# A change to a kernel

A Trainium2 kernel in raw Bass for eight cores. Each change is traced through the code before it is run; then its result is given, and at the end why.

## The inputs

From the reference program:

~~~python
kernel_name = 'mk_prb_d1_jaxref_2048_a9c745'
~~~

The reference program's inputs, by name, type and shape, before any split over the cores:

~~~text
L0_attn_x: float32 [2, 8192, 2048]
L0_attn_Wq: float32 [2048, 2048]
L0_attn_bq: float32 [2048]
L0_attn_Wk: float32 [2048, 512]
L0_attn_bk: float32 [512]
L0_attn_Wv: float32 [2048, 512]
L0_attn_bv: float32 [512]
L0_attn_Wo: float32 [2048, 2048]
L0_attn_bo: float32 [2048]
L0_ffn_wq_gate: int32 [5632, 2048]
L0_ffn_s_gate: float32 [5632]
L0_ffn_wq_up: int32 [5632, 2048]
L0_ffn_s_up: float32 [5632]
L0_ffn_wq_down: int32 [2048, 5632]
L0_ffn_s_down: float32 [2048]
~~~

## The kernel

This version passes the check below. Parts that the changes do not touch are left out, as marked.

~~~python
import contextlib
import math
import numpy as np
import concourse.bass as bass
import concourse.mybir as mybir
from concourse.bass_utils import run_bass_kernel_spmd
F32 = mybir.dt.float32
BF16 = mybir.dt.bfloat16
I32 = mybir.dt.int32
U8 = mybir.dt.uint8
AF = mybir.ActivationFunctionType
ALU = mybir.AluOpType
AX = mybir.AxisListType
T = 8192
D = 2048
OWN = 2048
HID = 5632
NCH = 16
NHT = 44
EXPS = 1.0 / math.sqrt(128.0)
LN_EPS = 1e-5
# ... lines 22 to 42 stand in the diff
    qsin_in = nc.dram_tensor("qsin", [128, OWN], F32, kind="ExternalInput").ap()
# ... lines 44 to 54 stand in the diff
        return nc.alloc_sbuf_tensor_at(name, shape, dt, offset=off).ap()
    BASE = 16896
    A0, B0_, C0, F0 = BASE, BASE + 94208, BASE + 126976, BASE + 159744
    FP = F0
    def fp_(name, shape, dt, nbytes):
        nonlocal FP
        ap = at(name, FP, shape, dt)
        FP += (nbytes + 31) & ~31
        return ap
    masks = fp_("masks_s", [128, 512], F32, 2048)
    bvb = fp_("bvb", [128, 512], F32, 2048)
    bqs = fp_("bqs", [128, 16], F32, 64)
    bks = fp_("bks", [128, 4], F32, 16)
    sgs = fp_("sgs", [128, 44], F32, 176)
    sus = fp_("sus", [128, 44], F32, 176)
    eps_c = fp_("eps_c", [128, 1], F32, 4)
    cb_c = fp_("cb_c", [1, 1], F32, 4)
    mk2 = fp_("mk2", [1, 4], F32, 16)
# ... lines 73 to 89 stand in the diff
    s3c = [fp_(f"s3c{i}", [128, 1], F32, 4) for i in range(2)]
    s4c = [fp_(f"s4c{i}", [128, 1], F32, 4) for i in range(2)]
    mcell = [fp_(f"mcell{i}", [128, 1], F32, 4) for i in range(2)]
    vcell = [fp_(f"vcell{i}", [128, 1], F32, 4) for i in range(2)]
    tcell = [fp_(f"tcell{i}", [128, 1], F32, 4) for i in range(2)]
    rcell = [fp_(f"rcell{i}", [128, 1], F32, 4) for i in range(2)]
    FP = (FP + 63) & ~63
    FL = FP
    assert FL - F0 <= 13312, FL - F0
# ... lines 99 to 109 left out
    wkv_f = at("wkv_f", FL + 16384, [128, 1024], F32)
    rp_a = at("rp_a", FL + 20480, [128, 512], F32)
    rp_b = at("rp_b", FL + 22528, [128, 512], F32)
    rp_c = at("rp_c", FL + 24576, [128, 512], F32)
    tbl = [at(f"tbl{i}", FL + 26624 + 4096 * i, [128, 1024], F32) for i in range(2)]
    sqst = at("sqst", FL + 34816, [128, 1024], F32)
    guT = at("guT", A0, [128, 44 * 1024], BF16)
    gu3 = guT.rearrange("p (a c) -> p a c", a=44)
    xnf = at("xnf", B0_, [128, 16 * 1024], BF16)
# ... lines 119 to 134 stand in the diff
    fstg = [at(f"fstg{i}", A0 + 69888 + 2048 * i, [128, 1024], BF16) for i in range(2)]
    attb = at("attb", A0 + 73984, [128, 8 * 128], BF16)
    sqa = at("sqa", A0 + 76032, [128, 512], BF16)
    xnq = at("xnq", A0 + 77056, [128, 16 * 512], BF16)
    xnq3 = xnq.rearrange("p (a c) -> p a c", a=16)
    qt = at("qt", B0_, [128, 8 * OWN], BF16)
    wqb8 = at("wqb8", C0, [128, 16 * 1024], BF16)
    wqb83 = wqb8.rearrange("p (a c) -> p a c", a=16)
    featT2 = at("featT2", C0, [128, 8 * OWN], BF16)
    f23 = featT2.rearrange("p (a c) -> p a c", a=8)
    ra_a = at("ra_a", FL, [128, 512], F32)
    ra_b = at("ra_b", FL + 2048, [128, 512], F32)
    ra_c = at("ra_c", FL + 4096, [128, 512], F32)
    qrope = at("qrope", FL + 6144, [128, 2 * OWN], F32)
# ... lines 149 to 163 stand in the diff
    AVF = [P[:, o:o + 129] for o in AVOFF]
    with contextlib.ExitStack() as stack:
        def sem(name):
            return stack.enter_context(nc.semaphore(name))
        s_const = sem("const_ld")
# ... lines 169 to 194 left out
        s_km = sem("k_norm_max")
        s_kmax = sem("k_running_max")
# ... lines 197 to 208 stand in the diff
        s_gc = sem("g_cast")
        s_uc = sem("u_cast")
        s_dc = sem("d_cast")
# ... lines 212 to 221 stand in the diff
        s_vh = sem("vh_ld")
# ... lines 223 to 245 left out
        s_att = sem("att_scaled")
# ... lines 247 to 253 stand in the diff
        s_xy_ld = [sem("xy_ld0"), sem("xy_ld1")]
        s_o = sem("o_mm")
# ... lines 256 to 263 stand in the diff
            S_BASE.append(S_BASE[-1] + 16 * qch_ + 16)
        def wait_kv_stage(e):
# ... lines 266 to 270 left out
            e.wait_ge(s_v_st[1], 512)
# ... lines 272 to 280 stand in the diff
                e.wait_ge(s_f_st[0], 256)
# ... lines 282 to 288 stand in the diff
            e.dma_start(out=sel_f[:], in_=sel_in[:, :]).then_inc(s_const, 16)
            e.dma_start(out=masks[:], in_=masks_in[:, :]).then_inc(s_const, 16)
            e.dma_start(out=bqs[:], in_=bq_t[:, :]).then_inc(s_const, 16)
            e.dma_start(out=bks[:], in_=bk_t[:, :]).then_inc(s_const, 16)
# ... lines 293 to 298 stand in the diff
                e.dma_start(out=wkv_f[:, 0:512], in_=wk3[dt]).then_inc(s_wkv_ld, 16)
                e.dma_start(out=wkv_f[:, 512:1024], in_=wv3[dt]).then_inc(s_wkv_ld, 16)
            for r in range(NCH):
# ... lines 302 to 308 left out
                for j in range(4 * r, 4 * r + 4):
                    if j >= 2:
                        e.wait_ge(s_xn, j - 1)
                        e.wait_ge(s_sq, 4 * (j - 1))
# ... lines 313 to 319 stand in the diff
                e.dma_start(out=xnf3[:, :, :],
                            in_=xo_pv[:, :, F * 1024:(F + 1) * 1024]).then_inc(s_xnf, 16)
                for ht in range(NHT):
                    n, pp = F * NHT + ht, ht % 2
                    if n >= 2:
                        e.wait_ge(s_gc, n - 1)
                    e.dma_start(out=wg8[pp][:], in_=wg_d[:, ht]).then_inc(s_g_ld[pp], 16)
# ... lines 327 to 337 stand in the diff
                else:
                    wait_attn(e, 0)
                for gl in range(2):
                    e.dma_start(out=kth[:, gl * T:(gl + 1) * T],
                                in_=kt_scr[2 * H + gl][:, :]).then_inc(s_kv, 16)
                if H == 0:
                    e.dma_start(out=qrope[:, 0:OWN], in_=qcos_in[:, :]).then_inc(s_kv, 16)
                    e.dma_start(out=qrope[:, OWN:2 * OWN], in_=qsin_in[:, :]).then_inc(s_kv, 16)
                for dt in range(16):
                    if dt >= 2:
                        e.wait_ge(s_wqc, 16 * H + dt - 1)
                    e.dma_start(out=wqf[:, (dt % 2) * 1024:(dt % 2) * 1024 + 1024],
                                in_=wq[dt * 128:(dt + 1) * 128, H * 1024:(H + 1) * 1024]
                                ).then_inc(s_wq_ld[dt % 2], 16)
                for qch in range(4):
                    if qch:
                        e.wait_ge(s_q, 32 * H + 8 * qch)
# ... lines 355 to 383 stand in the diff
                e.wait_ge(s_selev, 4 * (r + 1))
# ... lines 385 to 390 left out
                e.wait_ge(s_vev, 4 * (r + 1))
# ... lines 392 to 403 stand in the diff
                    wait_ffn(e)
# ... lines 405 to 416 left out
                                        ).then_inc(s_f_st[pr % 2], 16)
# ... lines 418 to 439 stand in the diff
            e.memset(vst[0][:], 0.0)
# ... lines 441 to 450 left out
            for r in range(NCH):
                rb = r % 2
                for jj in range(4):
# ... lines 454 to 467 left out
                    e.tensor_tensor(out=s3c[ib][:], in0=s3c[ib][:], in1=s4c[ib][:],
                                    op=ALU.add).then_inc(s_ln1, 1)
                    e.wait_ge(s_ln1, j + 1)
                    e.tensor_tensor(out=s2c[ib][:], in0=s2c[ib][:], in1=s3c[ib][:], op=ALU.add)
                    e.tensor_tensor(out=tcell[ib][:], in0=mcell[ib][:], in1=s1c[ib][:],
                                    op=ALU.mult).then_inc(s_ln2, 1)
                    e.wait_ge(s_ln2, j + 1)
                    e.tensor_tensor(out=vcell[ib][:], in0=s2c[ib][:], in1=tcell[ib][:],
                                    op=ALU.subtract).then_inc(s_var, 1)
# ... lines 477 to 479 left out
                    e.tensor_scalar(out=xnb[ib][:], in0=xb[ib][:], scalar1=mcell[ib][:],
                                    scalar2=rcell[ib][:], op0=ALU.subtract,
                                    op1=ALU.mult).then_inc(s_xn, 1)
# ... lines 483 to 496 left out
                for g in range(4):
# ... lines 498 to 501 left out
                    e.tensor_scalar(out=rp_a[:], in0=BK[2 + g % 2], scalar1=bks[:, g:g + 1],
                                    scalar2=None, op0=ALU.add).then_inc(s_kb, 1)
# ... lines 504 to 510 left out
                    e.tensor_tensor(out=rp_b[:], in0=rp_b[:], in1=tbl[rb][:, 512:1024],
                                    op=ALU.mult).then_inc(s_kr1, 1)
                    e.wait_ge(s_kr1, i + 1)
                    e.tensor_tensor(out=ktst[g % 2][:], in0=rp_c[:], in1=rp_b[:],
                                    op=ALU.add).then_inc(s_kt, 1)
                    e.wait_ge(s_kt, i + 1)
                    e.tensor_tensor(out=sqk[:], in0=ktst[g % 2][:], in1=ktst[g % 2][:],
                                    op=ALU.mult).then_inc(s_sqk, 1)
                    e.wait_ge(s_kn, i + 1)
                    e.reduce_max(out=tn[0:1, 0:1], in_=ROW, axis=AX.X).then_inc(s_km, 1)
# ... lines 521 to 523 left out
                for t4 in range(4):
# ... lines 525 to 527 left out
                    for g in range(4):
                        o = g * 516 + t4 * 129
                        vev = e.tensor_tensor(out=vst[rb][:, o:o + 128],
                                              in0=BK[4 + t4 % 2][:, g * 128:(g + 1) * 128],
# ... lines 532 to 584 stand in the diff
                else:
# ... lines 586 to 591 left out
                for qch in range(4):
                    for hl in range(8):
# ... lines 594 to 598 left out
                        e.tensor_scalar(out=ra_a[:], in0=BK[hl % 2], scalar1=bqs[:, h:h + 1],
                                        scalar2=None, op0=ALU.add).then_inc(s_qb, 1)
# ... lines 601 to 605 left out
                        e.tensor_tensor(out=ra_b[:], in0=ra_b[:],
                                        in1=qrope[:, OWN + qch * 512: OWN + (qch + 1) * 512],
                                        op=ALU.mult).then_inc(s_qr1, 1)
                        e.wait_ge(s_qr1, i + 1)
                        qs = qt[:, hl * OWN + qch * 512: hl * OWN + (qch + 1) * 512]
                        e.tensor_tensor(out=qs, in0=ra_c[:], in1=ra_b[:],
                                        op=ALU.add).then_inc(s_qk, 1)
                        e.wait_ge(s_qk, i + 1)
                        e.tensor_tensor(out=sqa[:], in0=qs, in1=qs,
                                        op=ALU.mult).then_inc(s_sqq, 1)
# ... lines 616 to 618 left out
                        if hl % 2 == 1:
# ... lines 620 to 625 left out
                            e.tensor_tensor(out=tn[0:1, 2:3], in0=tn[0:1, 2:3],
                                            in1=mk2[0:1, kg:kg + 1],
                                            op=ALU.mult).then_inc(s_c2, 1)
# ... lines 629 to 633 left out
                            e.tensor_copy(out=ccol[:, ci:ci + 1],
                                          in_=P[:, 3584:3585]).then_inc(s_cc, 1)
                for u in range(16 * H, 16 * H + 16):
# ... lines 637 to 661 left out
                    for hh in range(2):
                        hl = 2 * pr + hh
                        e.wait_ge(s_ft, 2 * u + hh + 1)
                        if H == 0:
                            if hh == 0 and u >= 2:
                                e.wait_ge(s_f_st[pr % 2], 32 * (u // 2))
                            e.tensor_copy(out=fstg[pr % 2][:, hh * 512:(hh + 1) * 512],
                                          in_=P[:, 3584:4096]).then_inc(s_fev, 1)
                        else:
# ... lines 671 to 698 stand in the diff
                    ib = j % 2
# ... lines 700 to 708 left out
                    e.activation(out=rcell[ib][:], in_=vcell[ib][:], func=AF.Ln, bias=eps_c[:],
                                 scale=1.0 / D).then_inc(s_lnv, 1)
                    e.wait_ge(s_lnv, j + 1)
                    e.activation(out=rcell[ib][:], in_=rcell[ib][:], func=AF.Exp,
                                 scale=-0.5).then_inc(s_rstd, 1)
                for i in range(4 * r, 4 * r + 4):
                    e.wait_ge(s_kb, i + 1)
                    e.copy(out=rp_b[0:64, :], in_=rp_a[64:128, :])
                    e.copy(out=rp_b[64:128, :], in_=rp_a[0:64, :]).then_inc(s_krot, 1)
            wait_kv_stage(e)
            for F in range(2):
# ... lines 720 to 738 stand in the diff
                else:
                    wait_attn(e, 0)
                for i in range(32 * H, 32 * H + 32):
                    e.wait_ge(s_qb, i + 1)
                    e.copy(out=ra_b[0:64, :], in_=ra_a[64:128, :])
                    e.copy(out=ra_b[64:128, :], in_=ra_a[0:64, :]).then_inc(s_qrot, 1)
# ... lines 745 to 777 left out
        def tensor_program(e):
            for r in range(NCH):
# ... lines 780 to 813 left out
                for t4 in range(4):
                    if 4 * r + t4 >= 2:
                        e.wait_ge(s_vev, 4 * r + t4 - 1)
                    for dt in range(16):
                        vmm = e.matmul(out=BK[4 + t4 % 2],
# ... lines 819 to 821 left out
                    vmm.then_inc(s_v, 1)
# ... lines 823 to 877 stand in the diff
                    wait_ffn(e)
# ... lines 879 to 923 left out
                for u in range(16 * H, 16 * H + 16):
# ... lines 925 to 947 left out
                    for hh in range(2):
# ... lines 949 to 951 left out
                        for k in range(4):
                            sl = hh * 4 + k
                            ftm = e.matmul(out=P[:, 3584 + k * 128: 3584 + (k + 1) * 128],
                                           lhsT=attb[:, sl * 128:(sl + 1) * 128],
                                           rhs=ident_bf[:], start=(k == 0), stop=(k == 3))
                        ftm.then_inc(s_ft, 1)
# ... lines 958 to 975 stand in the diff
        blk.gpsimd(gpsimd_program)
# ... lines 977 to 981 left out
def _rope_tables(positions):
# ... lines 983 to 986 left out
    kcos = np.ascontiguousarray(np.concatenate([cos, cos], axis=0).astype(np.float32))
    ksin = np.ascontiguousarray(np.concatenate([-sin, sin], axis=0).astype(np.float32))
    return kcos, ksin
def host_inmaps(L0_attn_x, L0_attn_Wq, L0_attn_bq, L0_attn_Wk, L0_attn_bk,
# ... lines 991 to 994 left out
    wq = np.ascontiguousarray(np.asarray(L0_attn_Wq, dtype=np.float32))
    wk = np.ascontiguousarray(np.asarray(L0_attn_Wk, dtype=np.float32))
    wv = np.ascontiguousarray(np.asarray(L0_attn_Wv, dtype=np.float32))
    wo = np.ascontiguousarray(np.asarray(L0_attn_Wo, dtype=np.float32))
# ... lines 999 to 1001 left out
    bo = np.asarray(L0_attn_bo, dtype=np.float32)
    wg = np.asarray(L0_ffn_wq_gate, dtype=np.int32)
    wu = np.asarray(L0_ffn_wq_up, dtype=np.int32)
    wd = np.asarray(L0_ffn_wq_down, dtype=np.int32)
    sg = np.asarray(L0_ffn_s_gate, dtype=np.float32)
    su = np.asarray(L0_ffn_s_up, dtype=np.float32)
    sd = np.asarray(L0_ffn_s_down, dtype=np.float32)
    wgH = np.ascontiguousarray(
        wg.astype(np.uint8).reshape(44, 128, 16, 128).transpose(3, 0, 2, 1))
# ... lines 1011 to 1024 stand in the diff
    for cid in range(8):
        b, c = cid // 4, cid % 4
        qcos, qsin = _rope_tables(4 * np.arange(OWN) + c)
# ... lines 1028 to 1030 left out
        for dblk in range(4):
            mask[:, dblk * 128:(dblk + 1) * 128] = np.where(
                128 * dblk + kp <= 4 * jq + c, 0.0, -1e9).astype(np.float32)
        sel = np.zeros((128, 32), dtype=np.float32)
# ... lines 1035 to 1044 stand in the diff
def kernel(**inputs):
    in_maps = host_inmaps(**inputs)
    nc = build_program()
    res = run_bass_kernel_spmd(nc, in_maps, core_ids=list(range(8)))
# ... lines 1049 to 1055 stand in the diff
    print("built ok")
~~~

## The check

Each version is built for the chip and then run in the instruction-level simulator with its race detector on. The run must end, and the outputs must be finite and agree with the reference within bounds. A version can fail by a data race, a semaphore race, a deadlock, NaN or inf, wrong values, a read of memory that it has not written, or a refusal by the build. The simulator fills memory that was never written with NaN and refuses most reads of bytes that still belong to an earlier tile.

## Change 1, to the kernel above

~~~diff
--- before.py
+++ after.py
@@ -22,21 +22,21 @@
 def build_program():
     nc = bass.Bass("TRN2", target_bir_lowering=False)
     x_in = nc.dram_tensor("x_full", [T, D], F32, kind="ExternalInput").ap()
-    x_own = nc.dram_tensor("x_own", [OWN, D], F32, kind="ExternalInput").ap()
+    x_ownT = nc.dram_tensor("x_ownT", [16, 128, OWN], F32, kind="ExternalInput").ap()
     wq = nc.dram_tensor("wq", [D, 2048], F32, kind="ExternalInput").ap()
     wk = nc.dram_tensor("wk", [D, 512], F32, kind="ExternalInput").ap()
     wv = nc.dram_tensor("wv", [D, 512], F32, kind="ExternalInput").ap()
-    wo = nc.dram_tensor("wo", [D, D], F32, kind="ExternalInput").ap()
+    wo = nc.dram_tensor("wo_t", [128, 16, 16, 128], F32, kind="ExternalInput").ap()
     bq_t = nc.dram_tensor("bq_t", [128, 16], F32, kind="ExternalInput").ap()
     bk_t = nc.dram_tensor("bk_t", [128, 4], F32, kind="ExternalInput").ap()
     bv_bc = nc.dram_tensor("bv_bc", [128, 512], F32, kind="ExternalInput").ap()
-    bo_bc = nc.dram_tensor("bo_bc", [128, 2048], F32, kind="ExternalInput").ap()
+    bo_t = nc.dram_tensor("bo_t", [128, 16], F32, kind="ExternalInput").ap()
     wg_d = nc.dram_tensor("wg8", [128, 44, 16, 128], U8, kind="ExternalInput").ap()
     wu_d = nc.dram_tensor("wu8", [128, 44, 16, 128], U8, kind="ExternalInput").ap()
-    wd_d = nc.dram_tensor("wd8", [128, 8, 11, 4, 256], U8, kind="ExternalInput").ap()
+    wd_d = nc.dram_tensor("wd8", [128, 16, 44, 128], U8, kind="ExternalInput").ap()
     sg_t = nc.dram_tensor("sg_t", [128, 44], F32, kind="ExternalInput").ap()
     su_t = nc.dram_tensor("su_t", [128, 44], F32, kind="ExternalInput").ap()
-    sd_bc = nc.dram_tensor("sd_bc", [128, 2048], F32, kind="ExternalInput").ap()
+    sd_t = nc.dram_tensor("sd_t", [128, 16], F32, kind="ExternalInput").ap()
     kcos_in = nc.dram_tensor("kcos", [128, T], F32, kind="ExternalInput").ap()
     ksin_in = nc.dram_tensor("ksin", [128, T], F32, kind="ExternalInput").ap()
     qcos_in = nc.dram_tensor("qcos", [128, OWN], F32, kind="ExternalInput").ap()
@@ -44,11 +44,11 @@
     masks_in = nc.dram_tensor("masks", [128, 512], F32, kind="ExternalInput").ap()
     ident_in = nc.dram_tensor("ident", [128, 128], F32, kind="ExternalInput").ap()
     sel_in = nc.dram_tensor("sel", [128, 32], F32, kind="ExternalInput").ap()
-    out = nc.dram_tensor("out", [OWN, D], F32, kind="ExternalOutput").ap()
+    out = nc.dram_tensor("out", [16, 128, OWN], F32, kind="ExternalOutput").ap()
     kt_scr = nc.dram_tensor("kt_scr", [4, 128, T], BF16, kind="Internal").ap()
     v_scr = nc.dram_tensor("v_scr", [4, 128, 64 * 129], BF16, kind="Internal").ap()
     xo_scr = nc.dram_tensor("xo_scr", [16, 128, OWN], BF16, kind="Internal").ap()
-    ff_scr = nc.dram_tensor("ff_scr", [16, 128, D], F32, kind="Internal").ap()
+    ff_scr = nc.dram_tensor("ff_scr", [16, 128, OWN], F32, kind="Internal").ap()
     ft_scr = nc.dram_tensor("ft_scr", [8, 128, OWN], BF16, kind="Internal").ap()
     xo_pv = xo_scr.rearrange("a p c -> p a c")
     def at(name, off, shape, dt):
@@ -73,17 +73,14 @@
     tn = fp_("tn", [1, 8], F32, 32)
     tnb = fp_("tnb", [1, 2], BF16, 4)
     ccol = fp_("ccol", [128, 16], F32, 64)
-    gu128 = fp_("gu128", [128, 8], F32, 32)
     ident_f = fp_("ident_f", [128, 128], F32, 512)
     ident_bf = fp_("ident_bf", [128, 128], BF16, 256)
     sel_f = fp_("sel_f", [128, 32], F32, 128)
     sel_bf = fp_("sel_bf", [128, 32], BF16, 64)
     ones_bf = fp_("ones_bf", [128, 1], BF16, 4)
     negr_bf = fp_("negr_bf", [1, 128], BF16, 256)
-    p128r_bf = fp_("p128r_bf", [1, 128], BF16, 256)
-    m128n = fp_("m128n", [1, 128], BF16, 256)
-    xrow = fp_("xrow", [1, 1024], F32, 4096)
-    xrow_bf = fp_("xrow_bf", [1, 1024], BF16, 2048)
+    sds = fp_("sds", [128, 16], F32, 64)
+    bos = fp_("bos", [128, 16], F32, 64)
     rinv = fp_("rinv", [128, 8], F32, 32)
     s1c = [fp_(f"s1c{i}", [128, 1], F32, 4) for i in range(2)]
     s2c = [fp_(f"s2c{i}", [128, 1], F32, 4) for i in range(2)]
@@ -119,16 +116,12 @@
     xnf3 = xnf.rearrange("p (a c) -> p a c", a=16)
     wgbx = [at(f"wgbx{i}", C0 + 4096 * i, [128, 2048], BF16) for i in range(2)]
     wubx = [at(f"wubx{i}", C0 + 8192 + 4096 * i, [128, 2048], BF16) for i in range(2)]
-    wdbx = at("wdbx", C0 + 16384, [128, 2 * 4 * 264], BF16)
-    wdbx4 = wdbx.rearrange("p (s a c) -> p s a c", s=2, a=4)
-    wg8 = [at(f"wg8_{i}", C0 + 20608 + 2048 * i, [128, 2048], U8) for i in range(2)]
-    wu8 = [at(f"wu8_{i}", C0 + 24704 + 2048 * i, [128, 2048], U8) for i in range(2)]
-    wd8s = [at(f"wd8_{i}", C0 + 28800 + 1024 * i, [128, 1024], U8) for i in range(2)]
-    wd8v = [w.rearrange("p (a c) -> p a c", a=4) for w in wd8s]
-    fgo = [at(f"fgo{i}", FL + 4096 + 2048 * i, [128, 512], F32) for i in range(4)]
-    dst = [at(f"dst{i}", FL + 16384 + 1024 * i, [128, 256], F32) for i in range(2)]
-    sdb = at("sdb", FL + 18432, [128, 2048], F32)
-    dcol = at("dcol", FL + 26624, [128, 8], F32)
+    wg8 = [at(f"wg8_{i}", C0 + 16384 + 2048 * i, [128, 2048], U8) for i in range(2)]
+    wu8 = [at(f"wu8_{i}", C0 + 20480 + 2048 * i, [128, 2048], U8) for i in range(2)]
+    fgo = [at(f"fgo{i}", C0 + 24576 + 2048 * i, [128, 512], F32) for i in range(4)]
+    wd8s = [at(f"wd8_{i}", FL + 5632 * i, [128, 44 * 128], U8) for i in range(2)]
+    wdb = [at(f"wdb{i}", FL + 11264 + 11264 * i, [128, 44 * 128], BF16) for i in range(2)]
+    dst = [at(f"dst{i}", FL + 33792 + 2048 * i, [128, 512], F32) for i in range(2)]
     kth = at("kth", A0, [128, 2 * T], BF16)
     vh = at("vh", A0 + 32768, [128, 2 * 64 * 129], BF16)
     ptb = [at(f"ptb{i}", A0 + 65792 + 2048 * i, [128, 1024], BF16) for i in range(2)]
@@ -149,15 +142,12 @@
     wqf = at("wqf", FL + 22528, [128, 2048], F32)
     featT1 = at("featT1", A0, [128, 8 * OWN], BF16)
     f13 = featT1.rearrange("p (a c) -> p a c", a=8)
-    wobp = [at(f"wob{i}", A0 + 32768 + 16384 * i, [128, 16 * 512], BF16)
-            for i in range(2)]
-    wob3p = [w.rearrange("p (a c) -> p a c", a=16) for w in wobp]
-    wof = [at("wof0", FL, [128, 512], F32),
-           at("wof1", FL + 22528, [128, 512], F32)]
-    xo4 = [at(f"xo4_{i}", FL + 2048 + 2048 * i, [128, 512], F32) for i in range(2)]
-    yf4 = [at(f"yf4_{i}", FL + 6144 + 2048 * i, [128, 512], F32) for i in range(2)]
-    ost = [at(f"ost{i}", FL + 10240 + 2048 * i, [128, 512], F32) for i in range(2)]
-    bob = at("bob", FL + 14336, [128, 2048], F32)
+    W4 = A0 + 32768
+    wof = [at(f"wof{i}", W4 + 8192 * i, [128, 2048], F32) for i in range(2)]
+    wob = [at(f"wob{i}", W4 + 16384 + 4096 * i, [128, 2048], BF16) for i in range(2)]
+    xo4 = [at(f"xo4_{i}", W4 + 24576 + 8192 * i, [128, 2048], F32) for i in range(2)]
+    yf4 = [at(f"yf4_{i}", W4 + 40960 + 8192 * i, [128, 2048], F32) for i in range(2)]
+    ost = [at(f"ost{i}", W4 + 57344 + 8192 * i, [128, 2048], F32) for i in range(2)]
     P = nc.alloc_psum_tensor("P", [128, 4096], F32).ap()
     BK = [P[:, 512 * i: 512 * (i + 1)] for i in range(8)]
     AVOFF = [2048, 2177, 2306, 2560, 2689, 2818, 3072, 3201]
@@ -197,12 +187,7 @@
         s_v = sem("v_mm")
         s_vev = sem("v_evicted")
         s_v_st = [sem("v_st0"), sem("v_st1")]
-        s_sd = sem("sd_ld")
-        s_wdm = sem("wd_ones")
         s_xnf = sem("xnf_ld")
-        s_xr = sem("xrow_mm")
-        s_xrow = sem("xrow_evicted")
-        s_xrb = sem("xrow_bf")
         s_g_ld = [sem("g_ld0"), sem("g_ld1")]
         s_u_ld = [sem("u_ld0"), sem("u_ld1")]
         s_d_ld = [sem("d_ld0"), sem("d_ld1")]
@@ -212,10 +197,8 @@
         s_g = sem("g_mm")
         s_u = sem("u_mm")
         s_gs = sem("g_silu")
-        s_us = sem("u_scaled")
         s_gu = sem("gu")
         s_dm = sem("d_mm")
-        s_dcol = sem("d_col")
         s_dev = sem("d_evicted")
         s_d_st = [sem("d_st0"), sem("d_st1")]
         s_kv = sem("kth_ld")
@@ -247,7 +230,7 @@
         s_ft = sem("att_transposed")
         s_fev = sem("att_evicted")
         s_f_st = [sem("f_st0"), sem("f_st1")]
-        s_p4a = sem("bo_and_even_feat_ld")
+        s_p4a = sem("even_feat_ld")
         s_p4b = sem("odd_feat_ld")
         s_wo_ld = [sem("wo_ld0"), sem("wo_ld1")]
         s_woc = sem("wo_cast")
@@ -256,8 +239,6 @@
         s_oa = sem("xy_added")
         s_oe = sem("o_evicted")
         s_o_st = [sem("out_st0"), sem("out_st1")]
-        def d_mm_count(q, htg, tt):
-            return 18 * q + (htg + 1 if htg < 10 else 10 + tt + 1)
         UNITS = [(H, qch, pr) for H in range(2) for qch in range(4) for pr in range(4)]
         S_BASE = [0]
         for (_, qch_, _) in UNITS:
@@ -272,9 +253,9 @@
             e.wait_ge(s_kmax, 64)
             e.wait_ge(s_vev, 64)
         def wait_ffn(e):
-            e.wait_ge(s_dev, 128)
-            e.wait_ge(s_d_st[0], 1024)
-            e.wait_ge(s_d_st[1], 1024)
+            e.wait_ge(s_dev, 64)
+            e.wait_ge(s_d_st[0], 512)
+            e.wait_ge(s_d_st[1], 512)
         def wait_attn(e, H):
             e.wait_ge(s_fev, 32 * (H + 1))
             if H == 0:
@@ -282,7 +263,6 @@
                 e.wait_ge(s_f_st[1], 256)
         wk3 = wk.rearrange("(a p) f -> a p f", p=128)
         wv3 = wv.rearrange("(a p) f -> a p f", p=128)
-        DT = [P[:, 512 * b: 512 * b + 257] for b in range(8)]
         ROW = P[0:1, 3584:4096]
         def sync_program(e):
             e.dma_start(out=ident_f[:], in_=ident_in[:, :]).then_inc(s_const, 16)
@@ -293,6 +273,8 @@
             e.dma_start(out=sgs[:], in_=sg_t[:, :]).then_inc(s_const, 16)
             e.dma_start(out=sus[:], in_=su_t[:, :]).then_inc(s_const, 16)
             e.dma_start(out=bvb[:], in_=bv_bc[:, :]).then_inc(s_const, 16)
+            e.dma_start(out=sds[:], in_=sd_t[:, :]).then_inc(s_const, 16)
+            e.dma_start(out=bos[:], in_=bo_t[:, :]).then_inc(s_const, 16)
             for dt in range(16):
                 if dt:
                     e.wait_ge(s_wkv, dt)
@@ -313,7 +295,6 @@
                     e.dma_start(out=xb[j % 2][:],
                                 in_=x_in[j * 128:(j + 1) * 128, :]).then_inc(s_x_ld[j % 2], 16)
             wait_kv_stage(e)
-            e.dma_start(out=sdb[:], in_=sd_bc[:, :]).then_inc(s_sd, 16)
             for F in range(2):
                 if F > 0:
                     e.wait_ge(s_u, 88 * F)
@@ -327,11 +308,10 @@
                     if n >= 2:
                         e.wait_ge(s_uc, n - 1)
                     e.dma_start(out=wu8[pp][:], in_=wu_d[:, ht]).then_inc(s_u_ld[pp], 16)
-                for m in range(88 * F, 88 * F + 88):
+                for m in range(16 * F, 16 * F + 16):
                     if m >= 2:
                         e.wait_ge(s_dc, m - 1)
-                    e.dma_start(out=wd8s[m % 2][:],
-                                in_=wd_d[:, (m % 88) // 11, m % 11]).then_inc(s_d_ld[m % 2], 16)
+                    e.dma_start(out=wd8s[m % 2][:], in_=wd_d[:, m % 16]).then_inc(s_d_ld[m % 2], 16)
             for H in range(2):
                 if H == 0:
                     wait_ffn(e)
@@ -355,29 +335,18 @@
                     e.dma_start(out=xnq3[:, :, :],
                                 in_=xo_pv[:, :, qch * 512:(qch + 1) * 512]).then_inc(s_xnq, 16)
             wait_attn(e, 1)
-            e.dma_start(out=bob[:], in_=bo_bc[:, :]).then_inc(s_p4a, 16)
             for ft in range(0, 8, 2):
                 e.dma_start(out=f13[:, ft, :], in_=ft_scr[ft][:, :]).then_inc(s_p4a, 16)
-            for dc in range(4):
-                for ft in range(16):
-                    w = 16 * dc + ft
-                    if w >= 2:
-                        e.wait_ge(s_woc, w - 1)
-                    e.dma_start(out=wof[ft % 2][:, :],
-                                in_=wo[ft * 128:(ft + 1) * 128, dc * 512:(dc + 1) * 512]
-                                ).then_inc(s_wo_ld[ft % 2], 16)
-                for tt in range(16):
-                    o = 16 * dc + tt
-                    if o >= 2:
-                        e.wait_ge(s_oe, o - 1)
-                    e.dma_start(out=xo4[tt % 2][:],
-                                in_=x_own[tt * 128:(tt + 1) * 128, dc * 512:(dc + 1) * 512]
-                                ).then_inc(s_xy_ld[tt % 2], 16)
-                    e.dma_start(out=yf4[tt % 2][:],
-                                in_=ff_scr[tt][:, dc * 512:(dc + 1) * 512]
-                                ).then_inc(s_xy_ld[tt % 2], 16)
-            e.wait_ge(s_o_st[0], 512)
-            e.wait_ge(s_o_st[1], 512)
+            for o in range(16):
+                if o >= 2:
+                    e.wait_ge(s_woc, o - 1)
+                e.dma_start(out=wof[o % 2][:], in_=wo[:, o]).then_inc(s_wo_ld[o % 2], 16)
+                if o >= 2:
+                    e.wait_ge(s_oe, 4 * (o - 1))
+                e.dma_start(out=xo4[o % 2][:], in_=x_ownT[o]).then_inc(s_xy_ld[o % 2], 16)
+                e.dma_start(out=yf4[o % 2][:], in_=ff_scr[o]).then_inc(s_xy_ld[o % 2], 16)
+            e.wait_ge(s_o_st[0], 128)
+            e.wait_ge(s_o_st[1], 128)
         def gpsimd_program(e):
             for r in range(NCH):
                 rb = r % 2
@@ -392,12 +361,12 @@
                 for g in range(4):
                     e.dma_start(out=v_scr[g][:, r * 516:(r + 1) * 516],
                                 in_=vst[rb][:, g * 516:(g + 1) * 516]).then_inc(s_v_st[rb], 16)
-            for q in range(16):
-                F, dc = q // 8, q % 8
-                for tt in range(8):
-                    e.wait_ge(s_dev, 8 * q + tt + 1)
-                    e.dma_start(out=ff_scr[F * 8 + tt][:, dc * 256:(dc + 1) * 256],
-                                in_=dst[tt % 2][:]).then_inc(s_d_st[tt % 2], 16)
+            for m in range(32):
+                F, o = m // 16, m % 16
+                for tc in range(2):
+                    e.wait_ge(s_dev, 2 * m + tc + 1)
+                    e.dma_start(out=ff_scr[o][:, F * 1024 + tc * 512:F * 1024 + (tc + 1) * 512],
+                                in_=dst[tc][:]).then_inc(s_d_st[tc], 16)
             for H in range(2):
                 if H == 0:
                     wait_kv_stage(e)
@@ -418,22 +387,17 @@
             wait_attn(e, 1)
             for ft in range(1, 8, 2):
                 e.dma_start(out=f13[:, ft, :], in_=ft_scr[ft][:, :]).then_inc(s_p4b, 16)
-            for dc in range(4):
-                for tt in range(16):
-                    o = 16 * dc + tt
-                    e.wait_ge(s_oe, o + 1)
-                    e.dma_start(out=out[tt * 128:(tt + 1) * 128, dc * 512:(dc + 1) * 512],
-                                in_=ost[tt % 2][:]).then_inc(s_o_st[tt % 2], 16)
-            e.wait_ge(s_o_st[0], 512)
-            e.wait_ge(s_o_st[1], 512)
+            for o in range(16):
+                e.wait_ge(s_oe, 4 * (o + 1))
+                e.dma_start(out=out[o], in_=ost[o % 2][:]).then_inc(s_o_st[o % 2], 16)
+            e.wait_ge(s_o_st[0], 128)
+            e.wait_ge(s_o_st[1], 128)
         def vector_program(e):
-            e.wait_ge(s_const, 128)
+            e.wait_ge(s_const, 160)
             e.tensor_copy(out=ident_bf[:], in_=ident_f[:])
             e.tensor_copy(out=sel_bf[:], in_=sel_f[:])
             e.memset(ones_bf[:], 1.0)
             e.memset(negr_bf[:], -1.0)
-            e.memset(p128r_bf[:], 128.0)
-            e.memset(m128n[:], -128.0)
             e.memset(eps_c[:], LN_EPS)
             e.memset(cb_c[:], -0.5 * math.log(128.0))
             e.memset(mk2[:], 0.0)
@@ -532,53 +496,42 @@
                                               in1=bvb[:, g * 128:(g + 1) * 128], op=ALU.add)
                     vev.then_inc(s_vev, 1)
             wait_kv_stage(e)
-            e.memset(wdbx[:], 128.0).then_inc(s_wdm, 1)
-            def evict_down(q):
-                dc = q % 8
-                for tt in range(8):
-                    uses = 4 * q + tt // 2
-                    if uses:
-                        e.wait_ge(s_d_st[tt % 2], 16 * uses)
-                    e.wait_ge(s_dcol, 8 * q + tt + 1)
-                    e.scalar_tensor_tensor(out=dst[tt % 2][:], in0=DT[tt][:, 0:256],
-                                           scalar=dcol[:, tt:tt + 1],
-                                           in1=sdb[:, dc * 256:(dc + 1) * 256],
-                                           op0=ALU.subtract, op1=ALU.mult).then_inc(s_dev, 1)
+            def cast_gate_up(n):
+                pp = n % 2
+                e.wait_ge(s_g_ld[pp], 16 * (n // 2 + 1))
+                if n >= 2:
+                    e.wait_ge(s_u, 2 * (n - 1))
+                e.tensor_scalar(out=wgbx[pp][:], in0=wg8[pp][:], scalar1=-128.0, scalar2=None,
+                                op0=ALU.add).then_inc(s_gc, 1)
+                e.wait_ge(s_u_ld[pp], 16 * (n // 2 + 1))
+                e.tensor_scalar(out=wubx[pp][:], in0=wu8[pp][:], scalar1=-128.0, scalar2=None,
+                                op0=ALU.add).then_inc(s_uc, 1)
+            def cast_down(m):
+                e.wait_ge(s_d_ld[m % 2], 16 * (m // 2 + 1))
+                if m >= 2:
+                    e.wait_ge(s_dm, 2 * (m - 1))
+                e.tensor_scalar(out=wdb[m % 2][:], in0=wd8s[m % 2][:], scalar1=-128.0,
+                                scalar2=None, op0=ALU.add).then_inc(s_dc, 1)
+            cast_gate_up(0)
             for F in range(2):
-                for tc in range(2):
-                    e.wait_ge(s_xr, 2 * F + tc + 1)
-                    e.tensor_copy(out=xrow[0:1, tc * 512:(tc + 1) * 512],
-                                  in_=ROW).then_inc(s_xrow, 1)
-                e.wait_ge(s_xrow, 2 * (F + 1))
-                e.tensor_copy(out=xrow_bf[:], in_=xrow[:]).then_inc(s_xrb, 1)
                 for ht in range(NHT):
-                    n, pp = F * NHT + ht, ht % 2
-                    e.wait_ge(s_g_ld[pp], 16 * (n // 2 + 1))
-                    if n >= 2:
-                        e.wait_ge(s_u, 2 * (n - 1))
-                    e.tensor_copy(out=wgbx[pp][:], in_=wg8[pp][:]).then_inc(s_gc, 1)
-                    e.wait_ge(s_u_ld[pp], 16 * (n // 2 + 1))
-                    e.tensor_copy(out=wubx[pp][:], in_=wu8[pp][:]).then_inc(s_uc, 1)
+                    n = F * NHT + ht
+                    if ht + 1 < NHT:
+                        cast_gate_up(n + 1)
+                    else:
+                        cast_down(16 * F)
                     for tc in range(2):
-                        e.wait_ge(s_us, 2 * n + tc + 1)
-                        e.tensor_tensor(out=gu3[:, ht, tc * 512:(tc + 1) * 512],
-                                        in0=fgo[2 * tc][:], in1=fgo[2 * tc + 1][:],
-                                        op=ALU.mult).then_inc(s_gu, 1)
+                        e.wait_ge(s_gs, 2 * n + tc + 1)
+                        e.wait_ge(s_u, 2 * n + tc + 1)
+                        e.scalar_tensor_tensor(out=gu3[:, ht, tc * 512:(tc + 1) * 512],
+                                               in0=BK[4 * (n % 2) + 2 + tc],
+                                               scalar=sus[:, ht:ht + 1],
+                                               in1=fgo[2 * (n % 2) + tc][:],
+                                               op0=ALU.mult, op1=ALU.mult).then_inc(s_gu, 1)
+                for m in range(16 * F + 1, 16 * F + 16):
+                    cast_down(m)
                 if F == 0:
-                    e.wait_ge(s_sd, 16)
-                    e.wait_ge(s_wdm, 1)
-                for dc in range(8):
-                    q = 8 * F + dc
-                    for htg in range(11):
-                        m = 11 * q + htg
-                        e.wait_ge(s_d_ld[m % 2], 16 * (m // 2 + 1))
-                        if m >= 2:
-                            e.wait_ge(s_dm, d_mm_count((m - 2) // 11, (m - 2) % 11, 7))
-                        e.tensor_copy(out=wdbx4[:, m % 2, :, 0:256],
-                                      in_=wd8v[m % 2][:, :, :]).then_inc(s_dc, 1)
-                        if htg == 0 and dc > 0:
-                            evict_down(q - 1)
-                evict_down(8 * F + 7)
+                    cast_gate_up(NHT)
             for H in range(2):
                 if H == 0:
                     wait_ffn(e)
@@ -671,28 +624,27 @@
                             e.tensor_copy(out=f23[:, hl, qch * 512:(qch + 1) * 512],
                                           in_=P[:, 3584:4096]).then_inc(s_fev, 1)
             wait_attn(e, 1)
-            for dc in range(4):
-                for ft in range(16):
-                    w = 16 * dc + ft
-                    e.wait_ge(s_wo_ld[ft % 2], 16 * (w // 2 + 1))
-                    if ft == 0 and dc >= 2:
-                        e.wait_ge(s_o, 16 * (dc - 1))
-                    e.tensor_copy(out=wob3p[dc % 2][:, ft, :],
-                                  in_=wof[ft % 2][:]).then_inc(s_woc, 1)
-                for tt in range(16):
-                    o = 16 * dc + tt
-                    e.wait_ge(s_o, o + 1)
-                    e.wait_ge(s_p4a, 80)
-                    e.wait_ge(s_xy_ld[tt % 2], 32 * (o // 2 + 1))
-                    if o >= 2:
-                        e.wait_ge(s_o_st[tt % 2], 16 * (o // 2))
-                    e.tensor_tensor(out=ost[tt % 2][:], in0=BK[tt % 2],
-                                    in1=bob[:, dc * 512:(dc + 1) * 512], op=ALU.add)
-                    e.tensor_tensor(out=xo4[tt % 2][:], in0=xo4[tt % 2][:], in1=yf4[tt % 2][:],
-                                    op=ALU.add).then_inc(s_oa, 1)
-                    e.wait_ge(s_oa, o + 1)
-                    e.tensor_tensor(out=ost[tt % 2][:], in0=ost[tt % 2][:], in1=xo4[tt % 2][:],
-                                    op=ALU.add).then_inc(s_oe, 1)
+            def cast_wo(o):
+                e.wait_ge(s_wo_ld[o % 2], 16 * (o // 2 + 1))
+                if o >= 2:
+                    e.wait_ge(s_o, 4 * (o - 1))
+                e.tensor_copy(out=wob[o % 2][:], in_=wof[o % 2][:]).then_inc(s_woc, 1)
+            cast_wo(0)
+            for o in range(16):
+                if o < 15:
+                    cast_wo(o + 1)
+                e.wait_ge(s_xy_ld[o % 2], 32 * (o // 2 + 1))
+                e.tensor_tensor(out=xo4[o % 2][:], in0=xo4[o % 2][:], in1=yf4[o % 2][:],
+                                op=ALU.add).then_inc(s_oa, 1)
+                e.wait_ge(s_oa, o + 1)
+                if o >= 2:
+                    e.wait_ge(s_o_st[o % 2], 16 * (o // 2))
+                for tc in range(4):
+                    e.wait_ge(s_o, 4 * o + tc + 1)
+                    e.scalar_tensor_tensor(out=ost[o % 2][:, tc * 512:(tc + 1) * 512],
+                                           in0=BK[4 * (o % 2) + tc], scalar=bos[:, o:o + 1],
+                                           in1=xo4[o % 2][:, tc * 512:(tc + 1) * 512],
+                                           op0=ALU.add, op1=ALU.add).then_inc(s_oe, 1)
         def scalar_program(e):
             for r in range(NCH):
                 for j in range(4 * r, 4 * r + 4):
@@ -720,19 +672,18 @@
                 for ht in range(NHT):
                     n = F * NHT + ht
                     for tc in range(2):
-                        fg, fu = fgo[2 * tc], fgo[2 * tc + 1]
                         e.wait_ge(s_g, 2 * n + tc + 1)
-                        if n:
-                            e.wait_ge(s_gu, 2 * n + tc - 1)
-                        e.activation(out=fg[:], in_=BK[tc], func=AF.Silu,
-                                     scale=sgs[:, ht:ht + 1]).then_inc(s_gs, 1)
-                        e.wait_ge(s_u, 2 * n + tc + 1)
-                        e.mul(out=fu[:], in_=BK[2 + tc],
-                              mul=sus[:, ht:ht + 1]).then_inc(s_us, 1)
-                for q in range(8 * F, 8 * F + 8):
-                    for tt in range(8):
-                        e.wait_ge(s_dm, d_mm_count(q, 10, tt))
-                        e.copy(out=dcol[:, tt:tt + 1], in_=DT[tt][:, 256:257]).then_inc(s_dcol, 1)
+                        if n >= 2:
+                            e.wait_ge(s_gu, 2 * (n - 2) + tc + 1)
+                        e.activation(out=fgo[2 * (n % 2) + tc][:], in_=BK[4 * (n % 2) + tc],
+                                     func=AF.Silu, scale=sgs[:, ht:ht + 1]).then_inc(s_gs, 1)
+                for m in range(16 * F, 16 * F + 16):
+                    for tc in range(2):
+                        e.wait_ge(s_dm, 2 * m + tc + 1)
+                        if m:
+                            e.wait_ge(s_d_st[tc], 16 * m)
+                        e.mul(out=dst[tc][:], in_=BK[2 * (m % 4) + tc],
+                              mul=sds[:, m % 16:m % 16 + 1]).then_inc(s_dev, 1)
             for H in range(2):
                 if H == 0:
                     wait_ffn(e)
@@ -823,55 +774,43 @@
             wait_kv_stage(e)
             for F in range(2):
                 e.wait_ge(s_xnf, 16 * (F + 1))
-                if F:
-                    e.wait_ge(s_dev, 64 * F)
-                for tc in range(2):
-                    if 2 * F + tc:
-                        e.wait_ge(s_xrow, 2 * F + tc)
-                    for dt in range(16):
-                        xr = e.matmul(out=ROW, lhsT=ones_bf[:],
-                                      rhs=xnf3[:, dt, tc * 512:(tc + 1) * 512],
-                                      start=(dt == 0), stop=(dt == 15))
-                    xr.then_inc(s_xr, 1)
-                e.wait_ge(s_xrb, F + 1)
                 for ht in range(NHT):
                     n, pp = F * NHT + ht, ht % 2
+                    b0 = 4 * pp
+                    e.wait_ge(s_gc, n + 1)
+                    if ht >= 2:
+                        e.wait_ge(s_gu, 2 * (n - 1))
+                    elif F:
+                        e.wait_ge(s_dev, 32 * F - 4 + 4 * ht)
+                    for tc in range(2):
+                        for dt in range(16):
+                            gmm = e.matmul(out=BK[b0 + tc],
+                                           lhsT=wgbx[pp][:, dt * 128:(dt + 1) * 128],
+                                           rhs=xnf3[:, dt, tc * 512:(tc + 1) * 512],
+                                           start=(dt == 0), stop=(dt == 15))
+                        gmm.then_inc(s_g, 1)
                     e.wait_ge(s_uc, n + 1)
                     for tc in range(2):
-                        if n:
-                            e.wait_ge(s_gs, 2 * n + tc - 1)
                         for dt in range(16):
-                            e.matmul(out=BK[tc], lhsT=wgbx[pp][:, dt * 128:(dt + 1) * 128],
-                                     rhs=xnf3[:, dt, tc * 512:(tc + 1) * 512],
-                                     start=(dt == 0), stop=False)
-                        e.matmul(out=BK[tc], lhsT=m128n[:],
-                                 rhs=xrow_bf[0:1, tc * 512:(tc + 1) * 512], start=False,
-                                 stop=True).then_inc(s_g, 1)
-                        if n:
-                            e.wait_ge(s_us, 2 * n + tc - 1)
-                        for dt in range(16):
-                            e.matmul(out=BK[2 + tc], lhsT=wubx[pp][:, dt * 128:(dt + 1) * 128],
-                                     rhs=xnf3[:, dt, tc * 512:(tc + 1) * 512],
-                                     start=(dt == 0), stop=False)
-                        e.matmul(out=BK[2 + tc], lhsT=m128n[:],
-                                 rhs=xrow_bf[0:1, tc * 512:(tc + 1) * 512], start=False,
-                                 stop=True).then_inc(s_u, 1)
-                e.wait_ge(s_gu, 88 * (F + 1))
-                for dc in range(8):
-                    q = 8 * F + dc
-                    for htg in range(11):
-                        m = 11 * q + htg
-                        e.wait_ge(s_dc, m + 1)
-                        for tt in range(8):
-                            if htg == 0 and dc > 0:
-                                e.wait_ge(s_dev, 8 * (q - 1) + tt + 1)
-                            for a in range(4):
-                                dmm = e.matmul(
-                                    out=DT[tt],
-                                    lhsT=gu3[:, htg * 4 + a, tt * 128:(tt + 1) * 128],
-                                    rhs=wdbx4[:, m % 2, a, 0:257],
-                                    start=(htg == 0 and a == 0), stop=(htg == 10 and a == 3))
-                            if tt == 7 or htg == 10:
+                            umm = e.matmul(out=BK[b0 + 2 + tc],
+                                           lhsT=wubx[pp][:, dt * 128:(dt + 1) * 128],
+                                           rhs=xnf3[:, dt, tc * 512:(tc + 1) * 512],
+                                           start=(dt == 0), stop=(dt == 15))
+                        umm.then_inc(s_u, 1)
+                for m in range(16 * F, 16 * F + 16):
+                    o = m % 16
+                    e.wait_ge(s_dc, m + 1)
+                    if o >= 4:
+                        e.wait_ge(s_dev, 2 * (m - 3))
+                    for ht in range(NHT):
+                        if o == 0 and (ht == 0 or ht > 40):
+                            e.wait_ge(s_gu, 88 * F + 2 * max(ht + 1, 41))
+                        for tc in range(2):
+                            dmm = e.matmul(out=BK[2 * (o % 4) + tc],
+                                           lhsT=wdb[m % 2][:, ht * 128:(ht + 1) * 128],
+                                           rhs=gu3[:, ht, tc * 512:(tc + 1) * 512],
+                                           start=(ht == 0), stop=(ht == NHT - 1))
+                            if ht == NHT - 1:
                                 dmm.then_inc(s_dm, 1)
             for H in range(2):
                 if H == 0:
@@ -958,18 +897,17 @@
             wait_attn(e, 1)
             e.wait_ge(s_p4a, 80)
             e.wait_ge(s_p4b, 64)
-            for dc in range(4):
-                e.wait_ge(s_woc, 16 * (dc + 1))
-                for tt in range(16):
-                    o = 16 * dc + tt
+            for o in range(16):
+                e.wait_ge(s_woc, o + 1)
+                for tc in range(4):
                     if o >= 2:
-                        e.wait_ge(s_oe, o - 1)
+                        e.wait_ge(s_oe, 4 * (o - 2) + tc + 1)
                     for ft in range(16):
                         f3 = f13 if ft < 8 else f23
-                        omm = e.matmul(out=BK[tt % 2],
-                                       lhsT=f3[:, ft % 8, tt * 128:(tt + 1) * 128],
-                                       rhs=wob3p[dc % 2][:, ft, :], start=(ft == 0),
-                                       stop=(ft == 15))
+                        omm = e.matmul(out=BK[4 * (o % 2) + tc],
+                                       lhsT=wob[o % 2][:, ft * 128:(ft + 1) * 128],
+                                       rhs=f3[:, ft % 8, tc * 512:(tc + 1) * 512],
+                                       start=(ft == 0), stop=(ft == 15))
                     omm.then_inc(s_o, 1)
         blk = stack.enter_context(nc.Block())
         blk.sync(sync_program)
@@ -1011,14 +949,15 @@
     wuH = np.ascontiguousarray(
         wu.astype(np.uint8).reshape(44, 128, 16, 128).transpose(3, 0, 2, 1))
     wdH = np.ascontiguousarray(
-        wd.astype(np.uint8).reshape(8, 256, 11, 4, 128).transpose(4, 0, 2, 3, 1))
+        wd.astype(np.uint8).reshape(16, 128, 44, 128).transpose(3, 0, 2, 1))
     bq_t = np.ascontiguousarray(bq.reshape(16, 128).T)
     bk_t = np.ascontiguousarray(bk.reshape(4, 128).T)
     bv_bc = np.ascontiguousarray(np.broadcast_to(bv, (128, 512)))
-    bo_bc = np.ascontiguousarray(np.broadcast_to(bo, (128, 2048)))
+    bo_t = np.ascontiguousarray(bo.reshape(16, 128).T)
+    woH = np.ascontiguousarray(wo.reshape(16, 128, 16, 128).transpose(1, 2, 0, 3))
     sg_t = np.ascontiguousarray(sg.reshape(44, 128).T)
     su_t = np.ascontiguousarray(su.reshape(44, 128).T)
-    sd_bc = np.ascontiguousarray(np.broadcast_to(sd, (128, 2048)))
+    sd_t = np.ascontiguousarray(sd.reshape(16, 128).T)
     kcos, ksin = _rope_tables(np.arange(T))
     ident = np.eye(128, dtype=np.float32)
     in_maps = []
@@ -1035,10 +974,10 @@
         sel[4 * np.arange(32) + c, np.arange(32)] = 1.0
         in_maps.append(dict(
             x_full=np.ascontiguousarray(x[b]),
-            x_own=np.ascontiguousarray(x[b, c::4]),
-            wq=wq, wk=wk, wv=wv, wo=wo, bq_t=bq_t, bk_t=bk_t, bv_bc=bv_bc,
-            bo_bc=bo_bc, wg8=wgH, wu8=wuH, wd8=wdH, sg_t=sg_t, su_t=su_t,
-            sd_bc=sd_bc, kcos=kcos, ksin=ksin, qcos=qcos, qsin=qsin,
+            x_ownT=np.ascontiguousarray(x[b, c::4].T).reshape(16, 128, OWN),
+            wq=wq, wk=wk, wv=wv, wo_t=woH, bq_t=bq_t, bk_t=bk_t, bv_bc=bv_bc,
+            bo_t=bo_t, wg8=wgH, wu8=wuH, wd8=wdH, sg_t=sg_t, su_t=su_t,
+            sd_t=sd_t, kcos=kcos, ksin=ksin, qcos=qcos, qsin=qsin,
             masks=mask, ident=ident, sel=sel,
         ))
     return in_maps
@@ -1049,7 +988,7 @@
     full = np.empty((2, T, D), dtype=np.float32)
     for cid in range(8):
         b, c = cid // 4, cid % 4
-        full[b, c::4] = res.results[cid]["out"]
+        full[b, c::4] = np.asarray(res.results[cid]["out"]).reshape(D, OWN).T
     return full
 if __name__ == "__main__":
     build_program()
~~~

### Trace

1. The hunks in order.
 - DRAM tensors: `x_ownT`, `wo_t`, `bo_t`, `wd8`, `sd_t` and `out` are reshaped to channel-major; `ff_scr` is `[16,128,OWN]`.
 - Constants: `gu128`, `p128r_bf`, `m128n`, `xrow` and `xrow_bf` go; `sds` and `bos` come.
 - FFN buffers: `wg8`, `wu8`, `fgo` at C0; `wd8s`, `wdb`, `dst` at FL.
 - Output-phase buffers: `wof`, `wob`, `xo4`, `yf4`, `ost` from `W4`; `bob` goes.
 - Semaphores: `s_sd`, `s_wdm`, `s_xr`, `s_xrow`, `s_xrb`, `s_us`, `s_dcol` go; `s_p4a` is renamed.
 - `wait_ffn` thresholds become 64, 512, 512.
 - Sync: two constant loads, new down-weight, wo, x and y loads; the `bob` and `sdb` loads go.
 - GpSimd: stores of `dst` and `ost`.
 - Vector: casts with -128, fused gate/up product, fused output add.
 - Scalar: Silu and down eviction.
 - Tensor: gate, up, down and output matmuls on eight banks.
 - Host packing and the final transpose.

2. Space. In C0, `fgo[3]` ends at 24576+8192 = 32768, exactly F0. At FL, `wd8s` ends at 11264, `wdb` at 33792, `dst` at 37888, below the end of `sqst` at 38912. `ost[1]` ends at A0+32768+73728 = A0+106496, which is B0+12288. That runs over `qt`, but its readers finish before `wait_attn(e, 1)`, and `featT2` begins at B0+32768. The overlap is harmless.

3. Constants. Eight loads existed on `s_const`; `sds` and `bos` make ten, so 160 matches `e.wait_ge(s_const, 160)`. Scalar reads `sds` only after `s_dm`, which follows `s_dc` from Vector, which follows that wait. Ordered.

4. Host layouts. `wd` becomes [p, o, ht, c]; `wd_d[:, m % 16]` gives lhsT with K = p and M = c for each `ht`. `wo` becomes [p, o, ft, c], and `bos[:, o:o + 1]` and `sds` are per output channel. `x_ownT` is channel by token, and the result is transposed back. The -128 zero point is applied in the cast; integers from -128 to 127 are exact in bf16. The values agree.

5. Gate/up slots. Does a cast overwrite weights in use? `cast_gate_up(n+1)` waits `s_u >= 2n`, so n-1 is finished; for n=1 it is 2, for n=42 it is 84. Tensor for n waits `s_gu >= 2*(n-1)`, so the product of n-2 has read its banks, and that product waited on `s_gs`. Scalar waits `2*(n-2)+tc+1` before reusing `fgo`. Each step has its prior reader covered.

6. Start of down. Does m=0 write banks 0,1 while Silu of n=42 reads them? Its first `s_gu` threshold is only 82. However, it also waits `s_dc >= 1`, and `cast_down(0)` stands in Vector's queue behind the product of n=42, which waited for `s_gs` 85 and 86. The Trainium skill's TensorE page calls ACT/DVE strict FIFO, so the Silu reads precede. Reads of `gu3` at ht 41, 42, 43 wait 84, 86, 88, so banks 2 to 7 are also released before m=1.

7. Down loop. m=4 waits `s_dev >= 2`, eviction of m=0; m=15 waits 24, eviction of m=11. F=1 waits 28 for banks 0-3 (m=12,13) and 32 for banks 4-7. `cast_down(m)` waits `s_dm >= 2*(m-1)`, freeing `wdb[m%2]`. `dst[tc]` waits `16*m`, the preceding store. Totals are 32*2 = 64 for `s_dev` and 32*16 = 512 per store semaphore, which `wait_ffn` requires. At the turn, `cast_gate_up(44)` waits `s_g_ld[0] >= 368` and `s_u >= 86`; Sync sends load 44 after `s_u >= 88` and `s_gc >= 43`, both reachable. No cycle here.

8. Operand legality. The FFN product reads one PSUM operand and `fgo` in SBUF, with an SBUF scalar; the output add has the same form. GpSimd only issues DMAs. Matmul outputs are 512 fp32, one bank. All legal.

9. Output-phase Sync and Vector handshake. At o=2 Sync waits `s_woc >= 1`, loads `wof[0]`, then waits `s_oe >= 4`. Vector has cast 0 and 1 and evicts o=0 before needing load 2. At o=15, `s_woc >= 14` and `s_oe >= 56` are reachable given matmuls. The bank wait `4*(o-2)+tc+1` frees each bank, and `s_o_st` reaches 8*16 = 128. This all presumes that Tensor starts.

10. Does Tensor start the output phase? Its unchanged lines are `e.wait_ge(s_p4a, 80)` and `e.wait_ge(s_p4b, 64)`. The `s_p4b` loads are ft 1,3,5,7, giving 64. On `s_p4a`, the old Sync code issued `bob` for 16 and then `for ft in range(0, 8, 2)`, four DMAs for 64: total 80. The diff removes `e.dma_start(out=bob[:], in_=bo_bc[:, :]).then_inc(s_p4a, 16)`. The loads left are ft 0,2,4,6, giving 64. The new `bos` load increments `s_const` instead. No other printed line increments `s_p4a`, and the old exact total of 80 is accounted for by the two printed sources. The wait for 80 cannot be met.

11. Consequence. Tensor stops before its first output matmul, so `s_o` stays 0. Vector casts wo 0 and 1, adds `xo4[0]`, and stops at `s_o >= 1`. Sync stops at `s_oe >= 4`, GpSimd likewise. The debugging page of the Trainium skill lists unsatisfiable semaphore waits as a cause of a hang.

12. Weighing. The riskiest overlap, down m=0 on banks 0,1, is closed by `s_dc`. Casts, layouts and space hold. The missing 16 on `s_p4a` is met on every schedule, after the FFN and attention have run, and no earlier fault was found. The forecast is a hang at Tensor's `s_p4a` wait.

Verdict before the run: it deadlocks (chance of passing: 3 in 100).

### Result

The version deadlocked.

~~~text
DeadlockException: Deadlock detected!
simulate(): machine quiescent with 5 timeline(s) still parked — deadlock:
  Core 0: PE is stuck at I-45793 (EventSemaphore, just before kernel.py:907): even_feat_ld (Sem186) is 64 and must be >= 80. Everything found on this core that adds to it has run; SP I-953 (DMACopy, kernel.py:339) is the last in program order.
  Core 0: PL is stuck at I-1473 (EventSemaphore, just before kernel.py:392): o_evicted (Sem195) is 0 and must be >= 4. DVE I-9533 (TensorScalarPtr, kernel.py:644) would add 1, but comes 1 instruction after I-9532, where DVE is stuck; 63 more instructions would add to it.
  Core 0: DVE is stuck at I-9532 (EventSemaphore, just before kernel.py:644): o_mm (Sem193) is 0 and must be >= 1. PE I-45811 (Matmult, kernel.py:907) would add 1, but comes 18 instructions after I-45793, where PE is stuck; 63 more instructions would add to it.
  Core 0: SP is stuck at I-962 (EventSemaphore, just before kernel.py:346): o_evicted (Sem195) is 0 and must be >= 4. DVE I-9533 (TensorScalarPtr, kernel.py:644) would add 1, but comes 1 instruction after I-9532, where DVE is stuck; 63 more instructions would add to it.
  Core 0: ACT is stuck at I-46897 (EventSemaphore, just after kernel.py:724): barrier_Pool_Activation_PE_DVE_SP_release (Sem97) is 0 and must be >= 1. PL I-46906 (EventSemaphore) would add 4, but comes 37 instructions after I-1473, where PL is stuck.
~~~

## Trying a fix

Step 10 found it: `even_feat_ld` (`s_p4a`) is 64, and PE wants 80. SP's parking at `s_oe` is step 11's consequence. A repair can make Tensor's threshold equal the four surviving loads' 64; restoring the `bob` load would undo intended work. `s_p4b` already matches.

~~~diff
--- before.py
+++ after.py
@@ -896,5 +896,5 @@
                         ftm.then_inc(s_ft, 1)
             wait_attn(e, 1)
-            e.wait_ge(s_p4a, 80)
+            e.wait_ge(s_p4a, 64)
             e.wait_ge(s_p4b, 64)
             for o in range(16):
~~~

Four loads of 16 reach 64 only when every even `f13` block has landed, so Tensor starts with complete data and `s_o` releases Vector, Sync and GpSimd. The output loop now runs for the first time: its `W4` buffers, bank waits, `wo_t` packing and 128 per store semaphore are the new exposure. `wait_attn(e, 1)` covers the reused space, and the counts close through o=15, so a second fault looks unlikely. Chance of passing: 92 in 100.

The patched version passed the check.

The pass confirms that the four even feature loads carry the wait, and that the output phase that the deadlock hid runs clean; the patched version was not run on a chip. The patch cures the fault: Tensor still waits for all four loads. It adds no order and gives up no part of the change. Another place to mend is Sync, where the `bos` load could supply the missing 16, if Vector's wait on `s_const` were lowered to 144 to match: Vector reads `bos` only after a wait on `s_o`, which follows Tensor's `s_p4a` wait (not tried).

## Why change 1 failed

A wait must not exceed the sum of all increments of its semaphore; the rule is the code's own arithmetic. In the passing kernel the `bob` load supplied the fifth 16. The repaired count is also a safe one, since the Trainium skill's DMA page states that a DMA's full 16 means that all its data has landed. A chip would hang too (not run), since nothing there adds the missing 16.

The trace in hindsight. Step 10 decided it, and it holds. Step 11 foretold where Tensor, Vector, Sync and GpSimd stop, and the message matches each one. The deadlocked run showed that gate/up and down (steps 5 to 7) and then attention reach the output phase without an earlier failure; only the run of the patched version tested the output handshake of step 9, and it passes. Step 10 leaned on left-out lines only in assuming no hidden increment of `s_p4a`, which the message confirms. No second fault showed.

To carry over. When a change removes or re-routes an instruction that increments a semaphore, re-add all increments that remain and compare the sum with every wait on that semaphore, including waits in another engine's unchanged lines.
